# A change to a kernel

A Trainium2 kernel in raw Bass. Each change is traced through the code before it is run; then its result is given, and at the end why.

## The inputs

The reference program's inputs, by name, type and shape:

~~~text
x: float32 [128, 128, 128]
adj: float32 [128, 128, 128]
L0_gnn_W_w: float32 [128, 128]
L0_gnn_W_b: float32 [128]
L0_gnn_a_w: float32 [256]
L0_gnn_a_b: float32 [1]
L0_ffn_ln_w: float32 [128]
L0_ffn_ln_b: float32 [128]
L0_ffn_W: float32 [128, 128]
L0_ffn_b: float32 [128]
L1_gnn_weight: float32 [256, 128]
L1_gnn_bias: float32 [128]
L1_ffn_Wr: float32 [128, 8]
L1_ffn_br: float32 [8]
L1_ffn_ln_g: float32 [8, 128]
L1_ffn_ln_b: float32 [8, 128]
L1_ffn_W1: float32 [8, 128, 512]
L1_ffn_b1: float32 [8, 512]
L1_ffn_W2: float32 [8, 512, 128]
L1_ffn_b2: float32 [8, 128]
~~~

## The kernel

This version passes the check below. Parts that the changes do not touch are left out, as marked.

~~~python
from contextlib import ExitStack
import concourse.bass as bass
from concourse import mybir
F32 = mybir.dt.float32
BF16 = mybir.dt.bfloat16
I32 = mybir.dt.int32
U32 = mybir.dt.uint32
F32R = mybir.dt.float32r
ALU = mybir.AluOpType
ACT = mybir.ActivationFunctionType
AX = mybir.AxisListType
P = 128
EPS = 1e-5
def network(nc, x, adj, W_w, W_b, a_w, a_b, ln_w, ln_b, F_W, F_b, G_w, G_b,
            R_w, R_b, E_g, E_b, E_W1, E_b1, E_W2, E_b2, out):
    B, N, D = x.shape
    assert N == P and D == P
    TILES = 8
    STREAMS = B // TILES
    ITERS = 30
    STEPS = STREAMS * ITERS
    NE = R_w.shape[1]
    H = E_W1.shape[2]
    HC = H // P
    TOKENS = B * N
    SLAB = 256
    SUBS = SLAB // P
    TOKEN, WEIGHT, SCALE, OFFSET = D, D + 1, D + 3, D + 4
    ROW = D + 5
    EXP_F, EXP_E = D, D + 1
    REGION = TOKENS + SLAB
    CHOICE = NE * REGION + SLAB
    SLABS = (TOKENS + NE * (SLAB - 1)) // SLAB
    SLABS += -SLABS % 4
    FAR = 1 << 20
    HELD, RING = 5, 4
    AWAY = STREAMS - HELD - RING
    def adj_slot(s):
        return s if s < HELD else HELD + (s - HELD) % RING
    def late_slot(s):
        return (s - HELD) % HELD
    with ExitStack() as ctx:
        def sb(name, shape, dt=F32):
            return ctx.enter_context(nc.sbuf_tensor(name, shape, dt))
        def sem(name):
            return ctx.enter_context(nc.semaphore(name))
        psum = ctx.enter_context(nc.psum_tensor("psum", [P, 8, 512], F32))
        def banks(first, n):
            return psum[:, first:first + n, :].rearrange("p b (t d) -> p (b t) d", d=D)
        def banks_of(first, width):
            return psum[:, first:first + 2, 0:3 * width].rearrange("p b (t d) -> p b t d", d=width)
        def bank_of(first, width):
            return psum[:, first + 2, 0:2 * width].rearrange("p (t d) -> p t d", d=width)
        ring = [banks(2 * j, 2) for j in range(4)]
        GW, NW = D + 2, D + 2
# ... lines 56 to 58 left out
        psQ, psM = ring[1], ring[2]
        psL = psum[:, 6, 0:TILES * NE].rearrange("p (t e) -> p t e", e=NE)
        psR = psum[:, 7, 0:TILES * 2 * NE].rearrange("p (t e) -> p t e", e=2 * NE)
        resid_all = sb("resid", [P, STREAMS, TILES, D])
        resid = [resid_all[:, s] for s in range(STREAMS)]
        state = [sb(f"state{s}", [P, TILES, ROW]) for s in range(STREAMS)]
        values = [t[:, :, 0:D] for t in state]
        turned_at = nc.sbuf_base
        turned_all = sb("turned", [P, 4, TILES, D])
        turned = [turned_all[:, j] for j in range(4)]
        adjT_all = sb("adjT", [P, HELD + RING, TILES, N])
        adjT = [adjT_all[:, j] for j in range(HELD + RING)]
        w1_parts = [nc.alloc_sbuf_tensor_at(f"w1_parts{j}", [P, 2, H], F32R, offset=turned_at + 4096 * j)
                    for j in range(2)]
        rows_T = [nc.alloc_sbuf_tensor_at(f"rows_T{j}", [P, 2, SLAB], F32R, offset=turned_at + 8192 + 2048 * j)
                  for j in range(2)]
        pair_stats = [sb(f"pair_stats{j}", [P, TILES // 2, 6]) for j in range(4)]
        x1_stats = [sb(f"x1_stats{j}", [P, TILES // 2, 6]) for j in range(4)]
        x_var = [sb(f"x_var{j}", [P, TILES]) for j in range(4)]
# ... lines 78 to 89 left out
        ident = sb("ident", [P, P])
# ... lines 91 to 116 left out
        slab_e = sb("slab_e", [P, 2, SLABS])
        slab_0 = sb("slab_0", [P, 2, SLABS])
        slab_row = sb("slab_row", [P, 2, SLABS], I32)
        slab_exp = sb("slab_exp", [P, 2 * SLABS], I32)
        tokens_out = [sb(f"tokens_out{j}", [P, SUBS], I32) for j in range(4)]
        pad = sb("pad", [P, SUBS, ROW], I32)
        PARAMS = 2 + HC
# ... lines 124 to 128 left out
        bias_mv = [sb(f"bias_mv{j}", [P, 4, P], BF16) for j in range(2)]
        def part(t, first, n):
            return t.rearrange("p t d -> p (t d)")[:, first:first + n]
        def by_tile(v, n):
            return v.rearrange("p (t d) -> p t d", t=n)
        prep_a, prep_b, prep_c = adjT[HELD], adjT[HELD + 1], adjT[HELD + 2]
# ... lines 135 to 151 left out
        before = part(turned[2], 0, SLABS * NE).rearrange("p (j e) -> p j e", e=NE)
        def over_resid(first, n):
            return resid_all[:, first:first + n].rearrange("p s t d -> p (s t d)")
        w1_all = over_resid(0, 4).rearrange("p (e h) -> p e h", e=NE)
        w2_all = over_resid(4, 4).rearrange("p (e c d) -> p e c d", e=NE, c=HC)
        b2_all = over_resid(8, 1).rearrange("p (e d) -> p e d", e=NE)
        rows_in = [by_tile(over_resid(9 + q // 2, 1)[:, 512 * (q % 2):512 * (q % 2) + SUBS * ROW], SUBS) for q in range(4)]
        normed = [by_tile(over_resid(11, 1)[:, SLAB * j:SLAB * (j + 1)], SUBS) for j in range(2)]
        turned_32 = [over_resid(11, 1)[:, SLAB * (2 + j):SLAB * (3 + j)] for j in range(2)]
        hidden = [over_resid(12 + j, 1).rearrange("p (c n) -> p c n", c=HC) for j in range(2)]
        y_out = [by_tile(over_resid(14, 1)[:, SLAB * q:SLAB * (q + 1)], SUBS) for q in range(4)]
        y_sum = [by_tile(over_resid(15, 1)[:, SLAB * j:SLAB * (j + 1)], SUBS) for j in range(2)]
        psX = [psum[:, j, 0:SLAB] for j in range(2)]
        psH = [psum[:, 2 + c, 0:SLAB] for c in range(HC)]
        psY = [by_tile(psum[:, 6 + j, 0:SLAB], SUBS) for j in range(2)]
        sorted_rows = nc.dram_tensor("sorted_rows", (2 * CHOICE, ROW), F32, kind="Internal").ap()
        adjT_dram = nc.dram_tensor("adjT_dram", (AWAY, P, TILES * N), F32, kind="Internal").ap()
# ... lines 169 to 218 left out
        x3_ready = sem("x3_ready")
# ... lines 220 to 234 left out
        scattered = [sem(f"scattered{k}") for k in range(2)]
        total_psum = sem("total_psum")
        table_step = sem("table_step")
        tables_ready = sem("tables_ready")
        pads_in = [sem(f"pads_in{k}") for k in range(2)]
        experts_in = [sem(f"experts_in{j}") for j in range(3)]
        slab_in = [sem(f"slab_in{q}") for q in range(4)]
        rows_normed = sem("rows_normed")
        slab_flip = sem("slab_flip")
        slab_32 = sem("slab_32")
        slab_hi = sem("slab_hi")
        w1_hi = sem("w1_hi")
        w1_split = sem("w1_split")
        slab_turned = sem("slab_turned")
        hidden_psum = sem("hidden_psum")
        hidden_ready = sem("hidden_ready")
        y_psum = sem("y_psum")
        y_biased = sem("y_biased")
        y_ready = sem("y_ready")
        y_stored = [sem(f"y_stored{q}") for q in range(4)]
# ... lines 255 to 257 left out
        A_STEPS, B_STEPS, C_STEPS = 3, 14, 3
        prep_ready = [0]
        block = ctx.enter_context(nc.Block())
        def wide(v, n=D):
            return v.unsqueeze(2).to_broadcast([P, v.shape[1], n])
        def halves(v):
            return v.rearrange("p (i h) -> p i h", h=2)
        def of_stats(t, which):
            return t[:, :, :].rearrange("p i (h e) -> p i h e", h=2)[:, :, :, which]
# ... lines 267 to 282 left out
        SILU_LAG, STATS_LAG, SCALE_LAG, FLIP_LAG, EVAC_LAG = 1, 2, 5, STREAMS - 3, STREAMS - 2
        POOL_TILES = 6
        PEEL_FROM, PEEL_EACH = STREAMS + 2, 3
        PEELED = PEEL_EACH * (GNN0_SLOTS - PEEL_FROM)
        Q_LAG, MIX_LAG, X3_LAG, ROWS_LAG, LOGIT_LAG, HOT_LAG, RANK_LAG, PLACE_LAG = 1, 2, 3, 4, 5, 6, 7, 8
        GNN1_SLOTS = STREAMS + PLACE_LAG
        def in_flight(k, *lags):
            return [k - lag if 0 <= k - lag < STREAMS else None for lag in lags]
        def stages(lags, k, base, peeled, tail):
            for lag in lags:
                j = k - lag
                if tail and j >= 0 or peeled and j < 0:
                    yield None, None
                else:
                    yield base + j, j % STREAMS
        @block.sync
        def _(sp):
            for dst, src in loads:
                sp.dma_start(dst, src).then_inc(weights_in, 16)
            for s in range(STREAMS):
                sp.dma_start(resid[s], xv[s]).then_inc(x_in[s], 16)
                sp.dma_start(values[s], av[s]).then_inc(adj_in[s], 16)
                if s == 0:
                    for dst, src in late_loads:
                        sp.dma_start(dst, src).then_inc(weights_late, 16)
            for j in range(AWAY):
                s = HELD + j
                sp.wait_ge(adjT_ready, s + 1)
                sp.dma_start(adjT_dram[j], adjT[adj_slot(s)].rearrange("p t d -> p (t d)")).then_inc(adj_away[j], 16)
            for j in range(AWAY):
                s = HELD + j
                sp.wait_ge(adj_away[j], 16)
                sp.wait_ge(mix_psum, s - HELD + 1)
                sp.dma_start(adjT[late_slot(s)].rearrange("p t d -> p (t d)"), adjT_dram[j]).then_inc(adj_back[j], 16)
            sp.wait_ge(x3_ready, 4)
            sp.dma_start(w1_all, E_W1.rearrange("e p h -> p e h")).then_inc(experts_in[0], 16)
            sp.wait_ge(x3_ready, 8)
            for e in range(NE):
                sp.dma_start(w2_all[:, e], E_W2[e].rearrange("(c p) d -> p c d", p=P)).then_inc(experts_in[1], 16)
            sp.wait_ge(x3_ready, 9)
            sp.dma_start(b2_all, E_b2.partition_broadcast(P)).then_inc(experts_in[2], 16)
            def fill(k):
                for e in range(NE + 1):
                    if e < NE:
                        c = k * NE + e
                        low = k * CHOICE + e * REGION
                        at = sp.value_load(pad_row[0:1, c:c + 1], min_val=low, max_val=low + TOKENS)
                        dst = sorted_rows[bass.ds(at, SLAB), :]
                    else:
                        dst = sorted_rows[k * CHOICE + NE * REGION:(k + 1) * CHOICE, :]
                    sp.dma_start(dst.rearrange("(t p) d -> p t d", t=SUBS),
                                 pad[:, :, :].bitcast(F32)).then_inc(pads_in[k], 16)
            def load_rows(k, j):
                at = sp.value_load(slab_row[0:1, k, j:j + 1], min_val=k * CHOICE,
                                   max_val=k * CHOICE + NE * REGION)
                sp.dma_start(rows_in[j % 4], sorted_rows[bass.ds(at, SLAB), :].rearrange("(t p) d -> p t d", p=P)
                             ).then_inc(slab_in[j % 4], 16)
            sp.wait_ge(tables_ready, 1)
            for k in range(2):
                fill(k)
            for k in range(2):
                sp.wait_ge(pads_in[k], 16 * (NE + 1))
                sp.wait_ge(scattered[k], 16 * STREAMS * TILES)
                for j in range(SLABS):
                    n = k * SLABS + j
                    if n >= 4:
                        sp.wait_ge(y_ready, n - 3)
                    load_rows(k, j)
            for q in range(4):
                sp.wait_ge(y_stored[q], 16 * SUBS * 2 * SLABS // 4)
        @block.gpsimd
        def _(pool):
            nc.gpsimd.memset(ident[:, :], 0.0).then_inc(pool_step, 1)
            nc.gpsimd.memset(minus_half[:, :], -0.5)
            nc.gpsimd.memset(minus_one[:, :], -1.0)
# ... lines 358 to 378 left out
            def rsqrt(dst, src, done, n):
                nc.gpsimd.tensor_tensor(dst, src, minus_half[:, 0:src.shape[1]], ALU.pow).then_inc(done, 1)
                pool.wait_ge(done, n + 1)
# ... lines 382 to 400 left out
            def iteration(base):
                for s in range(STREAMS):
                    pool.wait_ge(it_var, base + (s + 1))
                    nc.gpsimd.tensor_tensor(it_rstd[s % 8][:, :], it_vars[s % 4][:, :], minus_half[:, 0:TILES],
                                            ALU.pow).then_inc(it_pow, 1)
                    pool.wait_ge(it_pow, base + (s + 1))
                    nc.gpsimd.tensor_tensor(values[s][:, 0:POOL_TILES, :], values[s][:, 0:POOL_TILES, :],
                                            wide(it_rstd[s % 8][:, 0:POOL_TILES]), ALU.mult).then_inc(it_scaled, 1)
# ... lines 409 to 424 left out
            SCATTER_LAG = 6
# ... lines 426 to 469 left out
        def _(dve):
            chain = [0]
            def link(ins):
                chain[0] += 1
                ins.then_inc(prep_v, 1)
                dve.wait_ge(prep_v, chain[0])
# ... lines 476 to 519 left out
            def statistics(dst, src):
                for i in range(TILES // 2):
                    last = nc.vector.bn_stats(dst[:, i, :], src[:, 2 * i:2 * i + 2, :].rearrange("p t d -> p d t"))
                return last
            def variance(dst, src, scale=1.0 / D, offset=EPS):
                return nc.vector.tensor_scalar(halves(dst), of_stats(src, 2), scale, offset, ALU.mult, ALU.add)
# ... lines 526 to 614 left out
            def over_e(v):
                return v.unsqueeze(2).to_broadcast([P, TILES, NE])
            def over_t(v):
                return v.unsqueeze(1).to_broadcast([P, TILES, NE])
# ... lines 619 to 637 left out
            def route_a(s):
                c = s % 4
                linked, at = linker(a_step, s * A_STEPS)
                dve.wait_ge(x3_pow, s + 1)
                dve.wait_ge(logit_psum, s + 1)
                linked(nc.vector.tensor_tensor(logits[c][:, :, :], psL, over_e(row_rstd[c][:, 0, :]), ALU.mult))
                linked(nc.vector.tensor_tensor(logits[c][:, :, :], logits[c][:, :, :], over_t(br_b[:, :]), ALU.add))
                linked(nc.vector.tensor_reduce(edge[c][:, 0, :], logits[c][:, :, :], AX.X, ALU.max))
                assert at[0] == A_STEPS
                nc.vector.tensor_tensor(logits[c][:, :, :], logits[c][:, :, :], over_e(edge[c][:, 0, :]),
                                        ALU.subtract).then_inc(centred_logits, 1)
            def route_b(s):
                c = s % 4
                pr, ed, cd, ht = probs[c][:, :, :], edge[c], cand[:, :, :], hot[c]
                linked, at = linker(b_step, s * B_STEPS)
                dve.wait_ge(exps, s + 1)
                linked(nc.vector.tensor_reduce(ed[:, 1, :], pr, AX.X, ALU.add))
                linked(nc.vector.reciprocal(ed[:, 2, :], ed[:, 1, :]))
                linked(nc.vector.tensor_tensor(pr, pr, over_e(ed[:, 2, :]), ALU.mult))
                for k in range(2):
                    linked(nc.vector.tensor_reduce(ed[:, 3 + k, :], pr, AX.X, ALU.max))
                    linked(nc.vector.tensor_tensor(cd, pr, over_e(ed[:, 3 + k, :]), ALU.is_ge))
                    linked(nc.vector.tensor_tensor(cd, cd, over_t(descend[:, :]), ALU.mult))
                    linked(nc.vector.tensor_reduce(ed[:, 5 + k, :], cd, AX.X, ALU.max))
                    if k == 1:
                        nc.vector.tensor_tensor(ed[:, 7, :], ed[:, 3, :], ed[:, 4, :], ALU.add)
                    last = nc.vector.tensor_tensor(ht[:, :, k, :], over_t(descend[:, :]), over_e(ed[:, 5 + k, :]),
                                                   ALU.is_equal)
                    linked(last)
                    if k == 0:
                        linked(nc.vector.scalar_tensor_tensor(pr, ht[:, :, 0, :], -4.0, pr, ALU.mult, ALU.add))
                assert at[0] == B_STEPS
                nc.vector.reciprocal(ed[:, 1, :], ed[:, 7, :]).then_inc(hot_ready, 1)
                nc.vector.tensor_reduce(taken_new[c][:, :], ht[:, :, :, :].rearrange("p t k e -> p (k e) t"),
                                        AX.X, ALU.add)
# ... lines 673 to 699 left out
                    route_b(b)
                if a is not None:
                    route_a(a)
            table_at = [0]
            def table(ins):
                table_at[0] += 1
                ins.then_inc(table_step, 1)
                dve.wait_ge(table_step, table_at[0])
# ... lines 708 to 720 left out
            for k in range(2):
# ... lines 722 to 733 left out
                last = nc.vector.tensor_scalar(slab_exp[:, k * SLABS:(k + 1) * SLABS], slab_e[:, k, :], float(NE - 1),
                                               None, ALU.min)
            last.then_inc(tables_ready, 1)
            dve.wait_ge(tables_ready, 1)
            dve.wait_ge(experts_in[0], 16)
            dve.wait_ge(experts_in[2], 16)
            def expert_of(n):
                return dve.value_load(slab_exp[0:1, bass.ds(n, 1)], min_val=0, max_val=NE - 1)
            def normalize(j, q, b):
                rows = rows_in[q]
                dve.wait_ge(slab_in[q], j * 4 + 16)
                for t in range(SUBS):
                    last = nc.vector.tensor_scalar(normed[b][:, t, :], rows[:, t, 0:D], rows[:, t, SCALE:SCALE + 1],
                                                   rows[:, t, OFFSET:OFFSET + 1], ALU.mult, ALU.subtract)
                last.then_inc(rows_normed, 1)
            def split_weights(n, e, b, first):
                if not first:
                    dve.wait_ge(hidden_psum, (n - 1) * HC)
                dve.wait_ge(tables_ready, 1)
                w1 = w1_all[:, bass.ds(e, 1), :].rearrange("p o h -> p (o h)")
                nc.vector.tensor_copy(w1_parts[b][:, 0, :], w1).then_inc(w1_hi, 1)
                dve.wait_ge(w1_hi, n + 1)
                nc.vector.tensor_tensor(w1_parts[b][:, 1, :], w1, w1_parts[b][:, 0, :].bitcast(F32),
                                        ALU.subtract).then_inc(w1_split, 1)
            def split_rows(n, b):
                dve.wait_ge(slab_32, n + 1)
                nc.vector.tensor_copy(rows_T[b][:, 0, :], turned_32[b]).then_inc(slab_hi, 1)
                dve.wait_ge(slab_hi, n + 1)
                nc.vector.tensor_tensor(rows_T[b][:, 1, :], turned_32[b], rows_T[b][:, 0, :].bitcast(F32),
                                        ALU.subtract).then_inc(slab_turned, 1)
            def finish(j, n, q, e, again, k):
                rows = rows_in[q]
                dve.wait_ge(y_psum, n + 1)
                nc.vector.tensor_tensor(y_sum[q % 2], psY[q % 2], b2_all[:, bass.ds(e, 1), :].to_broadcast(
                    [P, SUBS, D]), ALU.add).then_inc(y_biased, 1)
                if again:
                    dve.wait_ge(y_stored[q], j * (4 * SUBS))
                nc.vector.tensor_copy(tokens_out[q][:, :], rows[:, :, TOKEN].bitcast(I32))
                dve.wait_ge(y_biased, n + 1)
                for t in range(SUBS):
                    weight = rows[:, t, WEIGHT + k:WEIGHT + k + 1]
                    if k == 0:
                        last = nc.vector.scalar_tensor_tensor(y_out[q][:, t, :], y_sum[q % 2][:, t, :], weight,
                                                              rows[:, t, 0:D], ALU.mult, ALU.add)
                    else:
                        last = nc.vector.tensor_scalar(y_out[q][:, t, :], y_sum[q % 2][:, t, :], weight, None, ALU.mult)
                last.then_inc(y_ready, 1)
            def step(j, q, k=0, back=True, again=True, early=False, left=4):
                if back:
                    m = j + (q - 2)
                    finish(j if q >= 2 else j - 4, m, (q - 2) % 4, expert_of(m), again, k)
                if left > 1:
                    m = j + (q + 1)
                    split_weights(m, expert_of(m), (q + 1) % 2, early)
                if left > 2:
                    normalize(j if q < 2 else j + 4, (q + 2) % 4, q % 2)
                if left > 1:
                    split_rows(j + (q + 1), (q + 1) % 2)
            LAST = 2 * SLABS - 4
            normalize(0, 0, 0)
            normalize(0, 1, 1)
            split_weights(0, expert_of(0), 0, True)
            split_rows(0, 0)
            for q in range(4):
                step(0, q, back=q >= 2, again=False, early=q == 0)
            for q in range(4):
                step(4, q, again=q >= 2)
            with dve.Fori(8, SLABS, 4) as j:
                for q in range(4):
                    step(j, q)
            for q in range(4):
                step(SLABS, q, k=int(q >= 2))
            with dve.Fori(SLABS + 4, LAST, 4) as j:
                for q in range(4):
                    step(j, q, k=1)
            for q in range(4):
                step(LAST, q, k=1, left=4 - q)
            for q in range(2, 4):
                finish(LAST, LAST + q, q, expert_of(LAST + q), True, 1)
        @block.scalar
        def _(act):
            def iteration(base, peeled=False, tail=False, slots=range(STREAMS)):
                for k in slots:
                    (n, s), (l, v) = stages([EVAC_LAG, SILU_LAG], k, base, peeled, tail)
                    if n is not None:
                        act.wait_ge(it_flip, n + 1)
                        nc.scalar.copy(turned[s % 4], ring[s % 4]).then_inc(it_turned, 1)
                    if peeled:
                        if k >= 4:
                            act.wait_ge(state_read, k - 3)
                        nc.scalar.activation(turned[k % 4], values[k], ACT.Tanh).then_inc(tanh_done, 1)
                    elif not tail:
                        act.wait_ge(product, base + (k - STREAMS + 1))
                        nc.scalar.activation(values[k], ring[k % 4], ACT.Tanh).then_inc(tanh_done, 1)
                    if l is not None:
                        act.wait_ge(state_read, l + 1)
                        nc.scalar.activation(values[v], values[v], ACT.Silu).then_inc(silu_done, 1)
# ... lines 831 to 870 left out
            for k in range(GNN1_SLOTS):
                a, b, f, e = in_flight(k, 0, Q_LAG, ROWS_LAG, HOT_LAG)
                if e is not None:
                    act.wait_ge(centred_logits, e + 1)
                    nc.scalar.activation(probs[e % 4][:, :, :], logits[e % 4][:, :, :], ACT.Exp).then_inc(exps, 1)
                if a is not None:
                    act.wait_ge(x2_flip, a + 1)
                    if a >= 3:
                        act.wait_ge(mix_psum, a - 2)
                    nc.scalar.copy(turned[a % 3], psF).then_inc(x2_turned, 1)
                if b is not None:
                    act.wait_ge(q_psum, b + 1)
                    nc.scalar.copy(values[b], psQ).then_inc(q_copied, 1)
                if f is not None:
                    act.wait_ge(r_flip, f + 1)
                    if f >= 1:
                        act.wait_ge(logit_psum, f)
                    nc.scalar.copy(turned[3], psF).then_inc(r_turned, 1)
            def expert_of(n):
                return act.value_load(slab_exp[0:1, bass.ds(n, 1)], min_val=0, max_val=NE - 1)
            def param(e, c):
                return params[:, bass.ds(e, 1), c:c + 1].rearrange("p o c -> p (o c)")
            def gelus(n, e, b):
                for c in range(HC):
                    act.wait_ge(hidden_psum, n * HC + (c + 1))
                    act.wait_ge(tables_ready, 1)
                    nc.scalar.activation(hidden[b][:, c, :], psH[c], ACT.Gelu, bias=param(e, 2 + c)
                                         ).then_inc(hidden_ready, 1)
            def turn(n, e, b):
                act.wait_ge(slab_flip, n + 1)
                act.wait_ge(tables_ready, 1)
                nc.scalar.activation(turned_32[b], psX[b], ACT.Identity, bias=param(e, 1), scale=param(e, 0)
                                     ).then_inc(slab_32, 1)
            def experts(j, end=False):
                for q in range(4):
                    gelus(j + q, expert_of(j + q), q % 2)
                    if not (end and q == 3):
                        turn(j + (q + 1), expert_of(j + (q + 1)), (q + 1) % 2)
            act.wait_ge(tables_ready, 1)
            turn(0, expert_of(0), 0)
            with act.Fori(0, 2 * SLABS - 4, 4) as j:
                experts(j)
            experts(2 * SLABS - 4, end=True)
        @block.tensor
        def _(pe):
            pe.wait_ge(consts_ready, 1)
# ... lines 917 to 921 left out
            nc.tensor.matmul(ring[1][:, 0, 8:10], wb_wide, cols_in[:, 0:2], start=True, stop=True)
            nc.tensor.matmul(ring[2][:, 0:2, :], mean_mat, wl[:, 2:4, :], start=True, stop=True).then_inc(prep_t, 1)
            pe.wait_ge(weights_late, 16 * len(late_loads))
            pe.wait_ge(prep_v, 5)
            nc.tensor.matmul(ring[2][:, 4, 0:NE], mean_mat, wr[:, :], start=True, stop=True)
            nc.tensor.matmul(ring[3][:, 0, :], lnb_wide, w_ffn_plain, start=True, stop=True).then_inc(prep_t, 1)
            nc.tensor.transpose(ring[1][:, 4, 0:(2 + HC) * NE], params_rows,
                                ident[0:(2 + HC) * NE, 0:(2 + HC) * NE]).then_inc(prep_t, 1)
            pe.wait_ge(prep_v, prep_ready[0])
            def flip(dst, src):
                for t in range(TILES):
                    last = nc.tensor.transpose(dst[:, t, :], src[:, t, :], ident[:, :])
                return last
# ... lines 935 to 980 left out
            def iteration(base, peeled=False, tail=False):
                for k in range(STREAMS):
                    (n, s), (m, r) = stages([FLIP_LAG, EVAC_LAG], k, base, peeled, tail)
                    if n is not None:
                        pe.wait_ge(it_scaled, n + 1)
                        pe.wait_ge(it_scaled_v, n + 1)
                        if tail and k >= 1:
                            pe.wait_ge(x2_ready, k)
                        else:
                            pe.wait_ge(state_read, n + (FLIP_LAG))
                        flip(ring[s % 4], values[s]).then_inc(it_flip, 1)
                    if m is not None:
                        pe.wait_ge(it_turned, m + 1)
                        rows(ring[r % 4], [(lambda t: turned[r % 4][:, t, :], lambda t: w_ffn[:, :])], bias=0
                             ).then_inc(product, 1)
# ... lines 996 to 1000 left out
            for k in range(GNN1_SLOTS):
# ... lines 1002 to 1046 left out
                if h is not None:
# ... lines 1048 to 1057 left out
                    nc.tensor.matmul(psR, ones_bf[:, :],
                                     taken_bf[:, :].unsqueeze(1).to_broadcast([P, TILES, 2 * NE]),
                                     start=False, stop=True, skip_group_check=True).then_inc(rank_psum, 1)
            pe.wait_ge(slots_ready, STREAMS)
            nc.tensor.matmul(psum[:, 0, 0:2 * NE], ones_bf[:, :], taken_bf[:, :], start=True,
                             stop=True).then_inc(total_psum, 1)
            pe.wait_ge(tables_ready, 1)
            def expert_of(n):
                return pe.value_load(slab_exp[0:1, bass.ds(n, 1)], min_val=0, max_val=NE - 1)
            def turn(n, b):
                pe.wait_ge(rows_normed, n + 1)
                for t in range(SUBS):
                    last = nc.tensor.transpose(psX[b][:, t * P:(t + 1) * P], normed[b][:, t, :], ident[:, :])
                last.then_inc(slab_flip, 1)
            def first_product(n, b, peeled):
                pe.wait_ge(w1_split, n + 1)
                pe.wait_ge(slab_turned, n + 1)
                for c in range(HC):
                    if not peeled:
                        pe.wait_ge(hidden_ready, (n - 1) * HC + (c + 1))
                    for m, (w, x) in enumerate(((0, 0), (0, 1), (1, 0))):
                        last = nc.tensor.matmul(psH[c], w1_parts[b][:, w, c * P:(c + 1) * P],
                                                rows_T[b][:, x, :], start=m == 0, stop=m == 2)
                    last.then_inc(hidden_psum, 1)
            def second_product(n, b, e, peeled):
                pe.wait_ge(hidden_ready, n * HC + HC)
                if not peeled:
                    pe.wait_ge(y_biased, n - 1)
                for t in range(SUBS):
                    for c in range(HC):
                        last = nc.tensor.matmul(psY[b][:, t, :], hidden[b][:, c, t * P:(t + 1) * P],
                                                w2_all[:, bass.ds(e, 1), c, :].rearrange("p o d -> p (o d)"),
                                                start=c == 0, stop=c == HC - 1, skip_group_check=True)
                last.then_inc(y_psum, 1)
            def experts(j, first=False, end=False):
                for q in range(4):
                    n = j + q
                    first_product(n, q % 2, first and q == 0)
                    if not (end and q == 3):
                        turn(j + (q + 1), (q + 1) % 2)
                    if not (first and q == 0):
                        second_product(j + (q - 1), (q - 1) % 2, expert_of(j + (q - 1)), first and q < 3)
            turn(0, 0)
            pe.wait_ge(experts_in[1], 16 * NE)
            experts(0, first=True)
            with pe.Fori(4, 2 * SLABS - 4, 4) as j:
                experts(j)
            experts(2 * SLABS - 4, end=True)
            second_product(2 * SLABS - 1, 1, expert_of(2 * SLABS - 1), False)
_INS = ["x", "adj", "L0_gnn_W_w", "L0_gnn_W_b", "L0_gnn_a_w", "L0_gnn_a_b", "L0_ffn_ln_w", "L0_ffn_ln_b",
        "L0_ffn_W", "L0_ffn_b", "L1_gnn_weight", "L1_gnn_bias", "L1_ffn_Wr", "L1_ffn_br", "L1_ffn_ln_g", "L1_ffn_ln_b", "L1_ffn_W1",
        "L1_ffn_b1", "L1_ffn_W2", "L1_ffn_b2"]
_OUTS = [((128, 128, 128), "float32")]
def kernel(**inputs):
# ... lines 1112 to 1117 left out
    for name in _INS:
        a = _np.ascontiguousarray(inputs[name])
        arrays[f"in_{name}_dram"] = a
        args.append(nc.dram_tensor(f"in_{name}_dram", a.shape, _mybir.dt.from_np(a.dtype), kind="ExternalInput").ap())
    for i, (shape, dtype) in enumerate(_OUTS):
        dt = _mybir.dt.from_np(_np.dtype(dtype))
        args.append(nc.dram_tensor(f"out_{i}_dram", shape, dt, kind="ExternalOutput").ap())
# ... lines 1125 to 1129 left out
~~~

## The check

Each version is built for the chip and then run in the instruction-level simulator with its race detector on. The run must end, and the outputs must be finite and agree with the reference within bounds. A version can fail by a data race, a semaphore race, a deadlock, NaN or inf, wrong values, a read of memory that it has not written, or a refusal by the build. The simulator fills memory that was never written with NaN and refuses most reads of bytes that still belong to an earlier tile.

## Change 1, to the kernel above

~~~diff
--- before.py
+++ after.py
@@ -59,19 +59,22 @@
         psQ, psM = ring[1], ring[2]
         psL = psum[:, 6, 0:TILES * NE].rearrange("p (t e) -> p t e", e=NE)
         psR = psum[:, 7, 0:TILES * 2 * NE].rearrange("p (t e) -> p t e", e=2 * NE)
+        resid_at = -(-nc.sbuf_base // 32) * 32
         resid_all = sb("resid", [P, STREAMS, TILES, D])
         resid = [resid_all[:, s] for s in range(STREAMS)]
         state = [sb(f"state{s}", [P, TILES, ROW]) for s in range(STREAMS)]
         values = [t[:, :, 0:D] for t in state]
-        turned_at = nc.sbuf_base
+        turned_at = -(-nc.sbuf_base // 32) * 32
         turned_all = sb("turned", [P, 4, TILES, D])
         turned = [turned_all[:, j] for j in range(4)]
+        adjT_at = -(-nc.sbuf_base // 32) * 32
         adjT_all = sb("adjT", [P, HELD + RING, TILES, N])
         adjT = [adjT_all[:, j] for j in range(HELD + RING)]
-        w1_parts = [nc.alloc_sbuf_tensor_at(f"w1_parts{j}", [P, 2, H], F32R, offset=turned_at + 4096 * j)
-                    for j in range(2)]
-        rows_T = [nc.alloc_sbuf_tensor_at(f"rows_T{j}", [P, 2, SLAB], F32R, offset=turned_at + 8192 + 2048 * j)
-                  for j in range(2)]
+        rows_T = [nc.alloc_sbuf_tensor_at(f"rows_T{j}", [P, 2, SLAB], F32R, offset=turned_at + 2048 * j)
+                  for j in range(4)]
+        w1_parts = [nc.alloc_sbuf_tensor_at(f"w1_parts{j}", [P, 2, H], F32R, offset=adjT_at + 4096 * j)
+                    for j in range(4)]
+        w1_split = nc.alloc_sbuf_tensor_at("w1_split", [P, 2, NE, H], F32R, offset=resid_at)
         pair_stats = [sb(f"pair_stats{j}", [P, TILES // 2, 6]) for j in range(4)]
         x1_stats = [sb(f"x1_stats{j}", [P, TILES // 2, 6]) for j in range(4)]
         x_var = [sb(f"x_var{j}", [P, TILES]) for j in range(4)]
@@ -117,7 +120,7 @@
         slab_e = sb("slab_e", [P, 2, SLABS])
         slab_0 = sb("slab_0", [P, 2, SLABS])
         slab_row = sb("slab_row", [P, 2, SLABS], I32)
-        slab_exp = sb("slab_exp", [P, 2 * SLABS], I32)
+        slab_exp = sb("slab_exp", [P, 2 * SLABS + 16], I32)
         tokens_out = [sb(f"tokens_out{j}", [P, SUBS], I32) for j in range(4)]
         pad = sb("pad", [P, SUBS, ROW], I32)
         PARAMS = 2 + HC
@@ -153,14 +156,16 @@
         def over_resid(first, n):
             return resid_all[:, first:first + n].rearrange("p s t d -> p (s t d)")
         w1_all = over_resid(0, 4).rearrange("p (e h) -> p e h", e=NE)
-        w2_all = over_resid(4, 4).rearrange("p (e c d) -> p e c d", e=NE, c=HC)
-        b2_all = over_resid(8, 1).rearrange("p (e d) -> p e d", e=NE)
-        rows_in = [by_tile(over_resid(9 + q // 2, 1)[:, 512 * (q % 2):512 * (q % 2) + SUBS * ROW], SUBS) for q in range(4)]
-        normed = [by_tile(over_resid(11, 1)[:, SLAB * j:SLAB * (j + 1)], SUBS) for j in range(2)]
-        turned_32 = [over_resid(11, 1)[:, SLAB * (2 + j):SLAB * (3 + j)] for j in range(2)]
-        hidden = [over_resid(12 + j, 1).rearrange("p (c n) -> p c n", c=HC) for j in range(2)]
-        y_out = [by_tile(over_resid(14, 1)[:, SLAB * q:SLAB * (q + 1)], SUBS) for q in range(4)]
-        y_sum = [by_tile(over_resid(15, 1)[:, SLAB * j:SLAB * (j + 1)], SUBS) for j in range(2)]
+        w2_all = over_resid(8, 4).rearrange("p (e c d) -> p e c d", e=NE, c=HC)
+        b2_all = over_resid(12, 1).rearrange("p (e d) -> p e d", e=NE)
+        rows_in = [by_tile(over_resid(13, 3)[:, SUBS * ROW * q:SUBS * ROW * (q + 1)], SUBS) for q in range(8)]
+        def over_adjT(first, n):
+            return adjT_all[:, 4:HELD + RING].rearrange("p s t d -> p (s t d)")[:, first:first + n]
+        hidden = [over_adjT(1024 * j, 1024).rearrange("p (c n) -> p c n", c=HC) for j in range(2)]
+        y_out = [by_tile(over_adjT(2048 + SLAB * q, SLAB), SUBS) for q in range(4)]
+        normed = [by_tile(over_adjT(3072 + SLAB * j, SLAB), SUBS) for j in range(2)]
+        turned_32 = [over_adjT(3584 + SLAB * j, SLAB) for j in range(2)]
+        y_sum = [by_tile(over_adjT(4096 + SLAB * j, SLAB), SUBS) for j in range(2)]
         psX = [psum[:, j, 0:SLAB] for j in range(2)]
         psH = [psum[:, 2 + c, 0:SLAB] for c in range(HC)]
         psY = [by_tile(psum[:, 6 + j, 0:SLAB], SUBS) for j in range(2)]
@@ -238,13 +243,14 @@
         tables_ready = sem("tables_ready")
         pads_in = [sem(f"pads_in{k}") for k in range(2)]
         experts_in = [sem(f"experts_in{j}") for j in range(3)]
-        slab_in = [sem(f"slab_in{q}") for q in range(4)]
+        slab_in = [sem(f"slab_in{q}") for q in range(8)]
+        w1_in = [sem(f"w1_in{q}") for q in range(4)]
         rows_normed = sem("rows_normed")
         slab_flip = sem("slab_flip")
         slab_32 = sem("slab_32")
         slab_hi = sem("slab_hi")
-        w1_hi = sem("w1_hi")
-        w1_split = sem("w1_split")
+        w1_rounded = sem("w1_rounded")
+        w1_left = sem("w1_left")
         slab_turned = sem("slab_turned")
         hidden_psum = sem("hidden_psum")
         hidden_ready = sem("hidden_ready")
@@ -286,6 +292,7 @@
         PEELED = PEEL_EACH * (GNN0_SLOTS - PEEL_FROM)
         Q_LAG, MIX_LAG, X3_LAG, ROWS_LAG, LOGIT_LAG, HOT_LAG, RANK_LAG, PLACE_LAG = 1, 2, 3, 4, 5, 6, 7, 8
         GNN1_SLOTS = STREAMS + PLACE_LAG
+        ROUND_FROM, LEFT_FROM = STREAMS, STREAMS + 2
         def in_flight(k, *lags):
             return [k - lag if 0 <= k - lag < STREAMS else None for lag in lags]
         def stages(lags, k, base, peeled, tail):
@@ -316,10 +323,10 @@
                 sp.dma_start(adjT[late_slot(s)].rearrange("p t d -> p (t d)"), adjT_dram[j]).then_inc(adj_back[j], 16)
             sp.wait_ge(x3_ready, 4)
             sp.dma_start(w1_all, E_W1.rearrange("e p h -> p e h")).then_inc(experts_in[0], 16)
-            sp.wait_ge(x3_ready, 8)
+            sp.wait_ge(x3_ready, 12)
             for e in range(NE):
                 sp.dma_start(w2_all[:, e], E_W2[e].rearrange("(c p) d -> p c d", p=P)).then_inc(experts_in[1], 16)
-            sp.wait_ge(x3_ready, 9)
+            sp.wait_ge(x3_ready, 13)
             sp.dma_start(b2_all, E_b2.partition_broadcast(P)).then_inc(experts_in[2], 16)
             def fill(k):
                 for e in range(NE + 1):
@@ -332,22 +339,38 @@
                         dst = sorted_rows[k * CHOICE + NE * REGION:(k + 1) * CHOICE, :]
                     sp.dma_start(dst.rearrange("(t p) d -> p t d", t=SUBS),
                                  pad[:, :, :].bitcast(F32)).then_inc(pads_in[k], 16)
-            def load_rows(k, j):
+            def load_rows(n):
+                k, j = n // SLABS, n % SLABS
+                if j == 0:
+                    sp.wait_ge(pads_in[k], 16 * (NE + 1))
+                    sp.wait_ge(scattered[k], 16 * STREAMS * TILES)
+                if n >= 8:
+                    sp.wait_ge(y_ready, n - 7)
                 at = sp.value_load(slab_row[0:1, k, j:j + 1], min_val=k * CHOICE,
                                    max_val=k * CHOICE + NE * REGION)
-                sp.dma_start(rows_in[j % 4], sorted_rows[bass.ds(at, SLAB), :].rearrange("(t p) d -> p t d", p=P)
-                             ).then_inc(slab_in[j % 4], 16)
+                sp.dma_start(rows_in[n % 8], sorted_rows[bass.ds(at, SLAB), :].rearrange("(t p) d -> p t d", p=P)
+                             ).then_inc(slab_in[n % 8], 16)
+            def load_weights(n):
+                e = sp.value_load(slab_exp[0:1, n:n + 1], min_val=0, max_val=NE - 1)
+                if n >= 4:
+                    sp.wait_ge(hidden_psum, (n - 3) * HC)
+                sp.dma_start(w1_parts[n % 4][:, :, :].bitcast(F32),
+                             w1_split[:, :, bass.ds(e, 1), :].bitcast(F32).rearrange("p w o h -> p w (o h)")
+                             ).then_inc(w1_in[n % 4], 16)
+            AHEAD = 3
             sp.wait_ge(tables_ready, 1)
+            sp.wait_ge(w1_left, NE // 2)
             for k in range(2):
                 fill(k)
-            for k in range(2):
-                sp.wait_ge(pads_in[k], 16 * (NE + 1))
-                sp.wait_ge(scattered[k], 16 * STREAMS * TILES)
-                for j in range(SLABS):
-                    n = k * SLABS + j
-                    if n >= 4:
-                        sp.wait_ge(y_ready, n - 3)
-                    load_rows(k, j)
+            for n in range(4):
+                load_weights(n)
+            for n in range(AHEAD):
+                load_rows(n)
+            for n in range(2 * SLABS):
+                if n >= 4:
+                    load_weights(n)
+                if n + AHEAD < 2 * SLABS:
+                    load_rows(n + AHEAD)
             for q in range(4):
                 sp.wait_ge(y_stored[q], 16 * SUBS * 2 * SLABS // 4)
         @block.gpsimd
@@ -700,6 +723,12 @@
                     route_b(b)
                 if a is not None:
                     route_a(a)
+                if 0 <= k - LEFT_FROM < NE // 2:
+                    e = 2 * (k - LEFT_FROM)
+                    dve.wait_ge(w1_rounded, k - LEFT_FROM + 1)
+                    nc.vector.tensor_tensor(w1_split[:, 0, e:e + 2, :], w1_all[:, e:e + 2, :],
+                                            w1_split[:, 1, e:e + 2, :].bitcast(F32), ALU.subtract
+                                            ).then_inc(w1_left, 1)
             table_at = [0]
             def table(ins):
                 table_at[0] += 1
@@ -735,81 +764,63 @@
                                                None, ALU.min)
             last.then_inc(tables_ready, 1)
             dve.wait_ge(tables_ready, 1)
-            dve.wait_ge(experts_in[0], 16)
             dve.wait_ge(experts_in[2], 16)
             def expert_of(n):
                 return dve.value_load(slab_exp[0:1, bass.ds(n, 1)], min_val=0, max_val=NE - 1)
-            def normalize(j, q, b):
-                rows = rows_in[q]
-                dve.wait_ge(slab_in[q], j * 4 + 16)
+            def normalize(j, o):
+                rows = rows_in[o % 8]
+                dve.wait_ge(slab_in[o % 8], j * 2 + 16 * (o // 8 + 1))
                 for t in range(SUBS):
-                    last = nc.vector.tensor_scalar(normed[b][:, t, :], rows[:, t, 0:D], rows[:, t, SCALE:SCALE + 1],
+                    last = nc.vector.tensor_scalar(normed[o % 2][:, t, :], rows[:, t, 0:D], rows[:, t, SCALE:SCALE + 1],
                                                    rows[:, t, OFFSET:OFFSET + 1], ALU.mult, ALU.subtract)
                 last.then_inc(rows_normed, 1)
-            def split_weights(n, e, b, first):
-                if not first:
-                    dve.wait_ge(hidden_psum, (n - 1) * HC)
-                dve.wait_ge(tables_ready, 1)
-                w1 = w1_all[:, bass.ds(e, 1), :].rearrange("p o h -> p (o h)")
-                nc.vector.tensor_copy(w1_parts[b][:, 0, :], w1).then_inc(w1_hi, 1)
-                dve.wait_ge(w1_hi, n + 1)
-                nc.vector.tensor_tensor(w1_parts[b][:, 1, :], w1, w1_parts[b][:, 0, :].bitcast(F32),
-                                        ALU.subtract).then_inc(w1_split, 1)
-            def split_rows(n, b):
-                dve.wait_ge(slab_32, n + 1)
-                nc.vector.tensor_copy(rows_T[b][:, 0, :], turned_32[b]).then_inc(slab_hi, 1)
-                dve.wait_ge(slab_hi, n + 1)
-                nc.vector.tensor_tensor(rows_T[b][:, 1, :], turned_32[b], rows_T[b][:, 0, :].bitcast(F32),
+            def split_rows(j, o):
+                dve.wait_ge(slab_32, j + (o + 1))
+                nc.vector.tensor_copy(rows_T[o % 4][:, 0, :], turned_32[o % 2]).then_inc(slab_hi, 1)
+                dve.wait_ge(slab_hi, j + (o + 1))
+                nc.vector.tensor_tensor(rows_T[o % 4][:, 1, :], turned_32[o % 2], rows_T[o % 4][:, 0, :].bitcast(F32),
                                         ALU.subtract).then_inc(slab_turned, 1)
-            def finish(j, n, q, e, again, k):
-                rows = rows_in[q]
-                dve.wait_ge(y_psum, n + 1)
-                nc.vector.tensor_tensor(y_sum[q % 2], psY[q % 2], b2_all[:, bass.ds(e, 1), :].to_broadcast(
+            def finish(j, o, k, again=True):
+                rows, out_at, at = rows_in[o % 8], y_out[o % 4], y_sum[o % 2]
+                e = expert_of(j + o)
+                dve.wait_ge(y_psum, j + (o + 1))
+                nc.vector.tensor_tensor(at, psY[o % 2], b2_all[:, bass.ds(e, 1), :].to_broadcast(
                     [P, SUBS, D]), ALU.add).then_inc(y_biased, 1)
                 if again:
-                    dve.wait_ge(y_stored[q], j * (4 * SUBS))
-                nc.vector.tensor_copy(tokens_out[q][:, :], rows[:, :, TOKEN].bitcast(I32))
-                dve.wait_ge(y_biased, n + 1)
+                    dve.wait_ge(y_stored[o % 4], j * (4 * SUBS) + 16 * SUBS * (o // 4))
+                nc.vector.tensor_copy(tokens_out[o % 4][:, :], rows[:, :, TOKEN].bitcast(I32))
+                dve.wait_ge(y_biased, j + (o + 1))
                 for t in range(SUBS):
                     weight = rows[:, t, WEIGHT + k:WEIGHT + k + 1]
                     if k == 0:
-                        last = nc.vector.scalar_tensor_tensor(y_out[q][:, t, :], y_sum[q % 2][:, t, :], weight,
+                        last = nc.vector.scalar_tensor_tensor(out_at[:, t, :], at[:, t, :], weight,
                                                               rows[:, t, 0:D], ALU.mult, ALU.add)
                     else:
-                        last = nc.vector.tensor_scalar(y_out[q][:, t, :], y_sum[q % 2][:, t, :], weight, None, ALU.mult)
+                        last = nc.vector.tensor_scalar(out_at[:, t, :], at[:, t, :], weight, None, ALU.mult)
                 last.then_inc(y_ready, 1)
-            def step(j, q, k=0, back=True, again=True, early=False, left=4):
-                if back:
-                    m = j + (q - 2)
-                    finish(j if q >= 2 else j - 4, m, (q - 2) % 4, expert_of(m), again, k)
-                if left > 1:
-                    m = j + (q + 1)
-                    split_weights(m, expert_of(m), (q + 1) % 2, early)
-                if left > 2:
-                    normalize(j if q < 2 else j + 4, (q + 2) % 4, q % 2)
-                if left > 1:
-                    split_rows(j + (q + 1), (q + 1) % 2)
-            LAST = 2 * SLABS - 4
-            normalize(0, 0, 0)
-            normalize(0, 1, 1)
-            split_weights(0, expert_of(0), 0, True)
+            def experts(j, k, first=False, end=False, turn_over=False):
+                for o in range(8):
+                    if not first or o >= 2:
+                        finish(j, o - 2, 0 if turn_over and o < 2 else k, not first or o >= 6)
+                    if not end or o < 5:
+                        normalize(j, o + 3)
+                    if not end or o < 6:
+                        split_rows(j, o + 2)
+            LAST = 2 * SLABS - 8
+            normalize(0, 0)
+            normalize(0, 1)
             split_rows(0, 0)
-            for q in range(4):
-                step(0, q, back=q >= 2, again=False, early=q == 0)
-            for q in range(4):
-                step(4, q, again=q >= 2)
-            with dve.Fori(8, SLABS, 4) as j:
-                for q in range(4):
-                    step(j, q)
-            for q in range(4):
-                step(SLABS, q, k=int(q >= 2))
-            with dve.Fori(SLABS + 4, LAST, 4) as j:
-                for q in range(4):
-                    step(j, q, k=1)
-            for q in range(4):
-                step(LAST, q, k=1, left=4 - q)
-            for q in range(2, 4):
-                finish(LAST, LAST + q, q, expert_of(LAST + q), True, 1)
+            normalize(0, 2)
+            split_rows(0, 1)
+            experts(0, 0, first=True)
+            with dve.Fori(8, SLABS, 8) as j:
+                experts(j, 0)
+            experts(SLABS, 1, turn_over=True)
+            with dve.Fori(SLABS + 8, LAST, 8) as j:
+                experts(j, 1)
+            experts(LAST, 1, end=True)
+            for o in range(6, 8):
+                finish(LAST, o, 1)
         @block.scalar
         def _(act):
             def iteration(base, peeled=False, tail=False, slots=range(STREAMS)):
@@ -886,6 +897,12 @@
                     if f >= 1:
                         act.wait_ge(logit_psum, f)
                     nc.scalar.copy(turned[3], psF).then_inc(r_turned, 1)
+                if 0 <= k - ROUND_FROM < NE // 2:
+                    e = 2 * (k - ROUND_FROM)
+                    if e == 0:
+                        act.wait_ge(experts_in[0], 16)
+                        act.wait_ge(x3_ready, 8)
+                    nc.scalar.copy(w1_split[:, 1, e:e + 2, :], w1_all[:, e:e + 2, :]).then_inc(w1_rounded, 1)
             def expert_of(n):
                 return act.value_load(slab_exp[0:1, bass.ds(n, 1)], min_val=0, max_val=NE - 1)
             def param(e, c):
@@ -901,16 +918,18 @@
                 act.wait_ge(tables_ready, 1)
                 nc.scalar.activation(turned_32[b], psX[b], ACT.Identity, bias=param(e, 1), scale=param(e, 0)
                                      ).then_inc(slab_32, 1)
+            ACT_SLABS = 12
             def experts(j, end=False):
-                for q in range(4):
-                    gelus(j + q, expert_of(j + q), q % 2)
-                    if not (end and q == 3):
-                        turn(j + (q + 1), expert_of(j + (q + 1)), (q + 1) % 2)
+                for o in range(ACT_SLABS):
+                    gelus(j + o, expert_of(j + o), o % 2)
+                    if not end or o < ACT_SLABS - 2:
+                        turn(j + (o + 2), expert_of(j + (o + 2)), o % 2)
             act.wait_ge(tables_ready, 1)
-            turn(0, expert_of(0), 0)
-            with act.Fori(0, 2 * SLABS - 4, 4) as j:
+            for n in range(2):
+                turn(n, expert_of(n), n)
+            with act.Fori(0, 2 * SLABS - ACT_SLABS, ACT_SLABS) as j:
                 experts(j)
-            experts(2 * SLABS - 4, end=True)
+            experts(2 * SLABS - ACT_SLABS, end=True)
         @block.tensor
         def _(pe):
             pe.wait_ge(consts_ready, 1)
@@ -1064,46 +1083,48 @@
             pe.wait_ge(tables_ready, 1)
             def expert_of(n):
                 return pe.value_load(slab_exp[0:1, bass.ds(n, 1)], min_val=0, max_val=NE - 1)
-            def turn(n, b):
-                pe.wait_ge(rows_normed, n + 1)
+            def turn(j, o):
+                pe.wait_ge(rows_normed, j + (o + 1))
                 for t in range(SUBS):
-                    last = nc.tensor.transpose(psX[b][:, t * P:(t + 1) * P], normed[b][:, t, :], ident[:, :])
+                    last = nc.tensor.transpose(psX[o % 2][:, t * P:(t + 1) * P], normed[o % 2][:, t, :], ident[:, :])
                 last.then_inc(slab_flip, 1)
-            def first_product(n, b, peeled):
-                pe.wait_ge(w1_split, n + 1)
-                pe.wait_ge(slab_turned, n + 1)
+            def first_product(j, o, first):
+                w1, x = w1_parts[o % 4], rows_T[o % 4]
+                pe.wait_ge(w1_in[o % 4], j * 4 + 16 * (o // 4 + 1))
+                pe.wait_ge(slab_turned, j + (o + 1))
                 for c in range(HC):
-                    if not peeled:
-                        pe.wait_ge(hidden_ready, (n - 1) * HC + (c + 1))
-                    for m, (w, x) in enumerate(((0, 0), (0, 1), (1, 0))):
-                        last = nc.tensor.matmul(psH[c], w1_parts[b][:, w, c * P:(c + 1) * P],
-                                                rows_T[b][:, x, :], start=m == 0, stop=m == 2)
+                    if not first:
+                        pe.wait_ge(hidden_ready, j * HC + ((o - 1) * HC + c + 1))
+                    for m, (w, r) in enumerate(((1, 0), (1, 1), (0, 0))):
+                        last = nc.tensor.matmul(psH[c], w1[:, w, c * P:(c + 1) * P], x[:, r, :],
+                                                start=m == 0, stop=m == 2)
                     last.then_inc(hidden_psum, 1)
-            def second_product(n, b, e, peeled):
-                pe.wait_ge(hidden_ready, n * HC + HC)
-                if not peeled:
-                    pe.wait_ge(y_biased, n - 1)
+            def second_product(j, o, e, first):
+                pe.wait_ge(hidden_ready, j * HC + (o * HC + HC))
+                if not first:
+                    pe.wait_ge(y_biased, j + (o - 1))
                 for t in range(SUBS):
                     for c in range(HC):
-                        last = nc.tensor.matmul(psY[b][:, t, :], hidden[b][:, c, t * P:(t + 1) * P],
+                        last = nc.tensor.matmul(psY[o % 2][:, t, :], hidden[o % 2][:, c, t * P:(t + 1) * P],
                                                 w2_all[:, bass.ds(e, 1), c, :].rearrange("p o d -> p (o d)"),
                                                 start=c == 0, stop=c == HC - 1, skip_group_check=True)
                 last.then_inc(y_psum, 1)
             def experts(j, first=False, end=False):
-                for q in range(4):
-                    n = j + q
-                    first_product(n, q % 2, first and q == 0)
-                    if not (end and q == 3):
-                        turn(j + (q + 1), (q + 1) % 2)
-                    if not (first and q == 0):
-                        second_product(j + (q - 1), (q - 1) % 2, expert_of(j + (q - 1)), first and q < 3)
-            turn(0, 0)
+                for o in range(8):
+                    first_product(j, o, first and o == 0)
+                    if not end or o < 6:
+                        turn(j, o + 2)
+                    if not first or o >= 1:
+                        second_product(j, o - 1, expert_of(j + (o - 1)), first and o < 3)
+            LAST = 2 * SLABS - 8
+            for n in range(2):
+                turn(0, n)
             pe.wait_ge(experts_in[1], 16 * NE)
             experts(0, first=True)
-            with pe.Fori(4, 2 * SLABS - 4, 4) as j:
+            with pe.Fori(8, LAST, 8) as j:
                 experts(j)
-            experts(2 * SLABS - 4, end=True)
-            second_product(2 * SLABS - 1, 1, expert_of(2 * SLABS - 1), False)
+            experts(LAST, end=True)
+            second_product(LAST, 7, expert_of(LAST + 7), False)
 _INS = ["x", "adj", "L0_gnn_W_w", "L0_gnn_W_b", "L0_gnn_a_w", "L0_gnn_a_b", "L0_ffn_ln_w", "L0_ffn_ln_b",
         "L0_ffn_W", "L0_ffn_b", "L1_gnn_weight", "L1_gnn_bias", "L1_ffn_Wr", "L1_ffn_br", "L1_ffn_ln_g", "L1_ffn_ln_b", "L1_ffn_W1",
         "L1_ffn_b1", "L1_ffn_W2", "L1_ffn_b2"]
~~~

### Trace

1. The diff, in order.
 - Allocation: `resid_at`, `turned_at` and `adjT_at` are rounded to 32. `rows_T` becomes four at `turned_at`, `w1_parts` four at `adjT_at`, and a tensor `w1_split` sits at `resid_at`. `slab_exp` gains 16 columns.
 - Views: `w2_all`, `b2_all` and `rows_in` (eight) move within resid; `hidden`, `y_out`, `normed`, `turned_32`, `y_sum` move to adjT.
 - Semaphores: eight `slab_in`; new `w1_in`, `w1_rounded`, `w1_left`; `w1_hi` and semaphore `w1_split` go.
 - Sync: x3 thresholds 12 and 13; `load_rows(n)`, `load_weights(n)`.
 - Vector: in-place subtract in the GNN1 slots; expert loop by 8, `split_weights` gone.
 - Scalar: rounding copies; loop by 12, turn two ahead.
 - Tensor: loop by 8, turn two ahead, weight order (1,0),(1,1),(0,0).

2. Sizes. `w1_all` fills 4 × 1024 floats and `psH` uses banks 2 to 5 below `psY`, so NE=8, H=512, HC=4. SLABS = 18424 // 256 = 71, padded to 72; 2*SLABS = 144. SUBS=2, ROW=133, AWAY=7.

3. Layout. `w1_split` is 2·8·512·4 = 32768 bytes, resid streams 0 to 7. Half 0 coincides with `w1_all`, half 1 with streams 4 to 7. `w2_all` takes 8 to 11, `b2_all` 12, and `rows_in` uses 8·266 = 2128 of 3072 floats in 13 to 15. `rows_T` uses 8192 of turned's 16384 bytes. `w1_parts` uses 16384 bytes, exactly adjT slots 0 to 3. The adjT views end at 4096+512 = 4608 of 5120 floats from slot 4. No overlap. Declared growth is 64 bytes plus rounding.

4. Are resid bytes overwritten before their last read? The scalar copies wait `act.wait_ge(x3_ready, 8)` before writing streams 4 to 7. The w2 load waits 12 and b2 waits 13, matching their new ends. `rows_in` loads follow `tables_ready`, after all streams. Closed by these counts.

5. Rounding. Scalar slots 16 to 19 wait `experts_in[0]`, copy experts 0-1 up to 6-7 into half 1 and increment `w1_rounded`. Vector slots 18 to 21 wait 1 to 4, then write `w1_all` minus half 1 over half 0. Each in-place pair has already been read by its own scalar copy. The removed vector wait on `experts_in[0]` is covered through `w1_rounded`. Half 1 is the rounded part and half 0 the remainder, so (1,0),(1,1),(0,0) is high·high, high·low, low·high, the old three products. Could the slots deadlock? Scalar slot 16 needs x3_ready 8 and a load issued after x3_ready 4, with sync earlier needing only mix_psum 7. All precede vector slot 18. GNN1_SLOTS = 24, so every pair is reached.

6. `load_weights`. Sync waits `w1_left` 4, which covers both halves transitively. For n ≥ 4 it waits `hidden_psum` (n-3)*HC: n=4 waits 4, slab 0's products; n=143 waits 560, slab 139's. The slot is then free. Tensor waits `j * 4 + 16 * (o // 4 + 1)`: slab 0 gives 16, slab 13 (j=8, o=5) 32+32 = 64, slab 143 (j=136, o=7) 544+32 = 576; four slots times 36 loads agree. Only one load per semaphore is open. Both sides are bitcast to F32 with shape [128, 2, 512], so there is no cast; the Trainium skill says casts need the GpSimd queue. A dynamic offset is in the free dimension. Whether the builder demands an F32R-typed writer for the matmul operand is not visible; the bytes were rounded by F32R writes.

7. `w1_parts` over adjT slots 0 to 3: the last readers are the mix matmuls. All streams pass x3, routing and `total_psum` before `tables_ready`, on which sync waits. The away copies were waited on by sync itself, and vector reaches `normed` only after `slab_in`, sent later by sync. The same chain covers the other adjT views.

8. `load_rows`. n ≥ 8 waits `y_ready` n-7, so finish(n-8) is complete: n=8 waits 1, n=143 waits 136. `normalize` waits `j*2 + 16*(o//8+1)`: slab 0: 16; slab 10 (j=0, o=10): 32; slab 143: 272+16 = 288 = 16·18. The k=1 waits sit at n=72.

9. Two-deep buffers.
 - `normed`: normalize(n) follows split_rows(n-2), whose `slab_32` n-1 implies the transpose of n-2 finished. In the opening, normalize 2 follows split 0 and normalize 3 follows split 1.
 - `psX`: turn(n) follows first_product(n-2), which waited `slab_turned` n-1, hence the scalar read.
 - `turned_32`: scalar turn(n) follows gelus(n-2), which needs that product, hence split_rows(n-2).
 - `rows_T`, four deep: split_rows(n) needs `slab_32` n+1, issued after gelus(n-2), so products of n-4 are done.
 - `hidden`: gelus(n) waits first_product(n), issued after second_product(n-2); the Trainium skill (TensorE) says matmuls complete in program order.
 - `psY`: second_product(n) waits `y_biased` n-1, finish(n-2). With `first`, o=1,2 skip it for slabs 0,1; slab 2 waits 1.
 - `psH`: waits `hidden_ready` (n-1)*4+c+1.

10. Cycle check at iteration o. Vector's split_rows(o+2) needs scalar turn(o+2), which needs tensor first_product(o) and turn(o+2). Those need split_rows(o) and normalize(o+2), from vector iterations o-2 and o-1. finish(o-2) needs second_product(o-2), in tensor iteration o-1. Sync at n needs first_product(n-4), then finish(n-5) for rows n+3; rows up to n+2 and weights up to n are already out. No cycle.

11. Loop ends. Vector: 0, Fori 8 to 64, 72, Fori 80 to 128, 136; 72 handles slabs 70 and 71 with k=0 by `turn_over`. At 136 normalize reaches o=7, split o=7, finish 134 to 141, then 142 and 143. Scalar: 0 to 120 by 12, then 132, turns up to 143. Tensor: 0, 8 to 128, 136, then second_product 143. Largest expert index read is 143, so the 16 unwritten `slab_exp` columns are never read.

12. `y_stored` wait is 8j + 32*(o//4): n=4 gives 32; j=8, o=-2 gives 64-32 = 32, correct for slab 6; the slot -2 % 4 is 2. The first four skip it. Pool's store lines are partly left out and unchanged; the slots and counts they meet are as before.

13. Forecast: a pass. The riskiest new access is the copy from `w1_split` into `w1_parts`, closed by `w1_left` 4, `hidden_psum` (n-3)*HC and `w1_in`. The residual risk is a builder check on F32R operands filled by a DMA, or on unseen users of the moved regions.

Verdict before the run: it passes the check (chance of passing: 80 in 100).

### Result

The version passed the check. It also gave the right result on a Trainium2 chip.

## Why change 1 passed

A near version failed with a data race:

~~~text
RaceCondition: Single-core race (core 0)
WRITE(adjT) without proper synchronization with prior op READ(adjT) which is PE instruction #10155, but this WRITE is only synchronized with PE instructions through #10154.
Prior Instruction I-16289 :  PE Matmult wait:S[rows_normed]>=1 out=[dt.float32@psum_set:[[4096, 128], [1, 128]]] in=[dt.float32@ident_set:[[128, 128], [1, 128]], dt.float32@adjT_set+7168:[[9216, 128], [1, 128]]] start_tensor_calc=True stop_tensor_calc=True is_transpose=True tile_size=(128, 128) tile_position=(0, 0) 
[cut]
~~~

From that version to this one:

~~~diff
--- before.py
+++ after.py
@@ -808,8 +808,9 @@
                         split_rows(j, o + 2)
             LAST = 2 * SLABS - 8
-            for n in range(3):
-                normalize(0, n)
-            for n in range(2):
-                split_rows(0, n)
+            normalize(0, 0)
+            normalize(0, 1)
+            split_rows(0, 0)
+            normalize(0, 2)
+            split_rows(0, 1)
             experts(0, 0, first=True)
             with dve.Fori(8, SLABS, 8) as j:
~~~

The opening of the vector engine's expert loop is the tight place. `normed` has two buffers, so `normalize(0, 2)` overwrites `normed[0]`, which the tensor engine's transposes of slab 0 read. Its own wait, `dve.wait_ge(slab_in[o % 8], ...)`, orders the load of its rows, not these transposes.

In the passing version `split_rows(0, 0)` stands before it. That call waits `slab_32` for 1. The scalar `turn` raises `slab_32` after waiting `slab_flip` for 1, and `slab_flip` is raised by the last transpose of slab 0. The Trainium skill (TensorE) says matmuls complete in program order, so both transposes have read `normed[0]`. `split_rows(0, 1)` then guards `normalize(0, 3)`, and inside `experts` each `normalize(j, o + 3)` follows `split_rows` of two slabs earlier.

The near version ran all three normalizes before any split. Its message names a tensor read waiting `rows_normed` for 1 at `adjT_set+7168`. In floats, slot 4 begins at 4096 and `normed[0]` is 3072 further, which gives 7168: slab 0's first transpose. The writer is not printed; it is likely `normalize(0, 2)`.

The rule, taken from the message and the code: a write into a reused buffer whose last reader is on another engine needs a wait reaching that reader. The order of calls supplies it here.

The trace in hindsight. The forecast was right. Step 9 decided it: "normalize 2 follows split 0 and normalize 3 follows split 1", with the chain through `slab_32`. Step 13 ranked the `w1_parts` copy as riskiest, while the near version broke at `normed`.

Step 5 is false in "sync earlier needing only mix_psum 7": that stretch also waits `adjT_ready` for 6 to 12 and each `adj_away` for 16. All of these fall before the expert weights, so its conclusion stands.

The pass settles step 6's doubt for this build: F32R operands filled through F32-bitcast DMA were accepted, and the chip's result was right. Step 12 rested partly on the left-out store lines, step 7 partly on left-out GNN1 lines.

To carry over. When a software pipeline over two-deep buffers is made deeper, check in its hand-written opening that each write to a reused buffer comes after a wait that reaches that buffer's last reader on the other engine, since the order of the calls may be the only guard.
